# A change to a kernel

A Trainium2 kernel in raw Bass. Each change is traced through the code before it is run; then its result is given, and at the end why.

## The inputs

From the reference program:

~~~python
kernel_name = 'mk_decoder_preln_d2_seqx_r8_ee9d0e'
~~~

The reference program's inputs, by name, type and shape:

~~~text
x: float32 [2, 512, 128]
ctx_1024: float32 [2, 154, 128]
mask_BxSxS2_bk1: bool [2, 512, 154]
L0_attn_w_qkv: float32 [384, 128]
L0_attn_w_proj: float32 [128, 128]
L0_attn_q_norm_w: float32 [8]
L0_attn_k_norm_w: float32 [8]
L0_xattn_Wq: float32 [128, 1024]
L0_xattn_Wk: float32 [128, 1024]
L0_xattn_Wv: float32 [128, 1024]
L0_xattn_Wo: float32 [1024, 128]
L0_xattn_bo: float32 [128]
L0_ffn_ln1_w: float32 [128]
L0_ffn_c_attn_w: float32 [128, 384]
L0_ffn_c_proj_w: float32 [128, 128]
L0_ffn_ln2_w: float32 [128]
L0_ffn_router_w: float32 [128, 8]
L0_ffn_w1: float32 [128, 2048]
L0_ffn_w2: float32 [2048, 128]
L1_xattn_Wq: float32 [128, 128]
L1_xattn_bq: float32 [128]
L1_xattn_Wk: float32 [128, 128]
L1_xattn_bk: float32 [128]
L1_xattn_Wv: float32 [128, 128]
L1_xattn_bv: float32 [128]
L1_ffn_rw1: float32 [128, 128]
L1_ffn_rb1: float32 [128]
L1_ffn_rw2: float32 [128, 8]
L1_ffn_rb2: float32 [8]
L1_ffn_we1: float32 [8, 128, 512]
L1_ffn_be1: float32 [8, 512]
L1_ffn_we2: float32 [8, 512, 128]
L1_ffn_be2: float32 [8, 128]
~~~

## The kernel

This version passes the check below. Parts that the changes do not touch are left out, as marked.

~~~python
from contextlib import ExitStack
import concourse.bass as bass
from concourse import mybir
P = 128
NB = 2
NT = 4
TOK = NT * P
CTX = 154
REM = CTX - P
RP = 32
HC = CTX // 2
H = 16
HD = 8
XD = 64
XC = H * XD // P
NP = H // 2
TERM = 6
SLOT = 64
E = 8
# ... lines 20 to 36 left out
def decoder(nc, a, out):
    with ExitStack() as ctx:
# ... lines 39 to 41 left out
        def sem(name):
            if name not in sems:
                sems[name] = ctx.enter_context(nc.semaphore(name))
            return sems[name]
        bank = [ctx.enter_context(nc.psum_tensor(f"bank{i}", [P, 512], FP)) for i in range(8)]
# ... lines 47 to 90 left out
        qk = sb("qk", [P, 2, NT * H, HD])
        rest = sb("rest", [P, 2, NT * H, HD])
        sq, rope_b = rest, rest
        rms_v = sb("rms_v", [P, 2 * NT * H])
        rms_l = sb("rms_l", [P, 2 * NT * H])
        rms_0 = sb("rms_0", [P, 2 * NT * H])
# ... lines 97 to 100 left out
        qs, ks = (slots[:, i, :].rearrange("p (n c) -> p n c", c=SLOT) for i in range(2))
        v9 = sb("v9", [P, NT, H, 32])
        o_quad = sb("o_quad", [P, TOK])
# ... lines 104 to 108 left out
        rsum = sb("rsum", [P, NT, 4])
        o_tok = sb("o_tok", [P, NT, P])
# ... lines 111 to 144 left out
        def tiles(b):
            return slice(NT * b, NT * b + NT)
        loads = [
# ... lines 148 to 153 left out
            ("qk_w", qk_w[:, 1, :], a["kn"].to_broadcast([P, HD])),
# ... lines 155 to 157 left out
            ("rows", rows[:, 0, :], a["bo"].to_broadcast([P, P])),
            ("rows", rows[:, 1, :], a["ln1"].to_broadcast([P, P])),
            ("rows", rows[:, 2, :], a["ln2"].to_broadcast([P, P])),
            ("rows", rows[:, 3, :], a["bv"].to_broadcast([P, P])),
# ... lines 162 to 172 left out
            ("l1r", rb2[:], a["rb2"].to_broadcast([P, E])),
# ... lines 174 to 178 left out
        for g, _, _ in loads:
            group_size[g] = group_size.get(g, 0) + 16
        def loaded(eng, group):
            eng.wait_ge(sem(f"load_{group}"), group_size[group])
        x_stored = sem("x_stored")
        z_ready = sem("z_ready")
        x_added = sem("x_added")
        zT_full = sem("zT_full")
        zT_ready = sem("zT_ready")
        setup = sem("setup")
        log_in, log_out = sem("log_in"), sem("log_out")
        zeroed = sem("zeroed")
        pre_full, pre_done = sem("pre_full"), sem("pre_done")
        qkv_bank = [bank[i] for i in (1, 2, 3, 0)]
# ... lines 193 to 196 left out
        def _(sp):
            for group, dst, src in loads:
                if group == "moe1":
                    sp.wait_ge(x_added, 4)
                sp.dma_start(dst, src).then_inc(sem(f"load_{group}"), 16)
            out_v = out.rearrange("b (t p) c -> p (b t) c", p=P)
            for b in range(NB):
                sp.wait_ge(x_added, 12 + b + 1)
                sp.dma_start(out_v[:, tiles(b), :], x[:, tiles(b), :]).then_inc(x_stored, 16)
            sp.wait_ge(x_stored, 16 * NB)
        @block.tensor
        def _(pe):
            mm, tr = nc.tensor.matmul, nc.tensor.transpose
            def context(part):
                some = CONTEXT_PARTS[part]
                for i in some:
                    if i >= 4:
                        pe.wait_ge(pre_done, i - 3)
                    o = context_bank(i)
                    kind, b, c = CONTEXT[i]
                    at = b * CTX
                    by_head = wv_x.rearrange("p (c h d) -> p c h d", h=2, d=XD)
                    if kind == "keys":
                        loaded(pe, "ctx")
                        loaded(pe, "wk_x")
                        last = mm(o[:, 0:CTX], wk_x[:, c * P:c * P + P], ctxT[:, at:at + CTX],
                                  start=True, stop=True)
                    elif kind == "values":
                        loaded(pe, "wv_x")
                        last = mm(o[:], ctxT[:, at:at + P], wv_x[:, 512 * c:512 * c + 512],
                                  start=True, stop=True)
                    elif kind == "rest":
                        for h in range(2):
                            last = mm(o[RP * h:RP * h + REM, :], ctxT[:, at + P:at + CTX], by_head[:, :, h, :],
                                      start=True, stop=True)
                    elif kind == "keys1":
                        loaded(pe, "l1kv")
                        last = mm(o[:, 0:CTX], wq_l1[:, 1, :], ctxT[:, at:at + CTX], start=True, stop=True)
                    else:
                        last = mm(o[0:HC, 0:P], ctxT[:, at + c * HC:at + c * HC + HC], wq_l1[:, 2, :],
                                  start=True, stop=True)
                    last.then_inc(pre_full, 1)
            def turn_z(s, b):
                pe.wait_ge(z_ready, 2 * s + b + 1)
                for t in range(NT):
                    last = tr(bank[0][:, t * P:t * P + P], z[:, NT * b + t, :], ident)
                last.then_inc(zT_full, 1)
            def transpose_z(s, b):
                turn_z(s, b)
                pe.wait_ge(zT_ready, zt_index(s, b) + 1)
            def project_qkv(s, b):
                n = 0 if s == 0 else 1
                S = lambda name: sem(f"a{s}_{name}")
                pe.wait_ge(zT_ready, zt_index(s, b) + 1)
                loaded(pe, "att0" if s == 0 else "att2")
                if b == 1:
                    pe.wait_ge(S("max_done"), 8 * NP)
                for t in range(NT):
                    mm(qkv_bank[t][:, 0:3 * P], zT[:, b, t * P:t * P + P], w_qkv[n][:],
                       start=True, stop=True).then_inc(S("qkv_full"), 1)
            def causal_attention(s, b):
                n = 0 if s == 0 else 1
                S = lambda name: sem(f"a{s}_{name}")
                if b == 0:
                    if s == 2:
                        pe.wait_ge(x_added, 2 * s)
# ... lines 263 to 269 stand in the diff
                    pe.wait_ge(pre_done, len(CONTEXT))
                    pe.wait_ge(setup, 1)
                    pe.wait_ge(zeroed, 2)
                def turn_qk(u):
                    g = NP * b + u
                    if u == 0:
                        pe.wait_ge(S("parts_ready"), 3 * (b + 1))
                    elif u < 3:
                        pe.wait_ge(S("qk_turned"), g)
                    else:
                        pe.wait_ge(S("qm_turned"), g - 1)
                    for j, src in enumerate((qs, ks)):
                        for t in range(NT):
                            at, to = t * H + 2 * u, j * TOK + t * P
                            last = tr(bank[0][:].bitcast(BF)[:, to:to + P],
                                      src[:, at:at + 2, :].rearrange("p h c -> p (h c)"), ident_bf[:])
                    last.then_inc(S("qk_full"), 1)
                def turn_qm(u):
                    g = NP * b + u
                    pe.wait_ge(S("max_ready"), g + 1)
                    pe.wait_ge(S("qk_turned"), NP * b + min(max(u + 2, 3), NP))
                    for t in range(NT):
                        at = t * H + 2 * u
                        last = tr(bank[0][:].bitcast(BF)[:, t * P:t * P + P],
                                  qs[:, at:at + 2, :].rearrange("p h c -> p (h c)"), ident_bf[:])
                    last.then_inc(S("qm_full"), 1)
                def raw_scores(u, some):
                    g = NP * b + u
# ... lines 298 to 307 left out
                def scores(u, c):
                    g = NP * b + u
# ... lines 310 to 313 left out
                    for j, at in CHUNKS[c % 3]:
                        k0, w = (1 + c // 3) * TOK + j * P, (NT - j) * P
                        mm(o[:, at:at + w], qkT[:, g % 3, k0:k0 + P], qmT[:, g % 2, j * P:TOK],
                           start=True, stop=False)
                        last = mm(o[:, at:at + P], ident_bf[:], causalT_bf[:], start=False, stop=True)
                    last.then_inc(S("scores_full"), 1)
                def values(u, j):
                    g = NP * b + u
                    if j == 0:
                        if u % 2 == 0 and u:
                            pe.wait_ge(S("o_done"), g // 2)
                        if u == 0 and b:
                            pe.wait_ge(x_added, 2 * s + b)
                        pe.wait_ge(S("pT_ready"), 6 * (g + 1))
                    w = (NT - j) * P
                    for hh in range(2):
                        quarter = 32 * (2 * (u % 2) + hh)
                        last = mm(bank[7][quarter:quarter + 32, j * P:TOK], v9[:, j, 2 * u + hh, :],
                                  pT[:, g % 2, hh, PT_AT[j]:PT_AT[j] + w], start=(j == 0), stop=(j == NT - 1))
                    if j == NT - 1:
                        last.then_inc(S("o_full"), 1)
                def turn_outputs(u):
                    pe.wait_ge(S("quad_ready"), (NP * b + u + 1) // 2)
                    for t in range(NT):
                        last = tr(bank[7][:, t * P:t * P + P], o_quad[:, t * P:t * P + P], ident)
                    last.then_inc(S("quad_full"), 1)
                turn_qk(0)
                raw_scores(0, range(3))
                turn_qk(1)
                raw_scores(0, range(3, 8))
                turn_qk(2)
                raw_scores(1, range(2))
                turn_qm(0)
# ... lines 347 to 352 stand in the diff
                        if u + 1 < NP and c < 4:
                            raw_scores(u + 1, (4 + c,))
                        if u + 2 < NP and c >= 3:
                            raw_scores(u + 2, (c - 3,))
                        if u >= 2 and u % 2 and c == 1:
                            turn_outputs(u - 2)
                        if u:
                            for j in value_steps[c]:
# ... lines 361 to 374 stand in the diff
                pe.wait_ge(S("o_done"), NP // 2 * (b + 1))
                for t in range(NT):
                    last = tr(bank[4][:, t * P:t * P + P], o_tok[:, t, :], ident)
                last.then_inc(S("oT_full"), 1)
                loaded(pe, "proj0" if s == 0 else "att2")
                pe.wait_ge(S("oT_ready"), b + 1)
                for t in range(NT):
                    last = mm(bank[7][:, t * P:t * P + P], oT[:, t * P:t * P + P], w_proj[n][:],
                              start=True, stop=True)
                last.then_inc(S("proj_full"), 1)
            def cross_attention(b):
                S = lambda name: sem(f"x_{name}")
                transpose_z(1, b)
                loaded(pe, "wq_x")
                pe.wait_ge(x_added, 2 + b)
# ... lines 390 to 406 left out
                def transposes(i):
# ... lines 408 to 415 left out
                    for hh in range(2):
                        at = (2 * (g % 2) + hh) * P
                        last = tr(o[:, at:at + P], xp[:, g % 4, hh, 0:P], ident)
# ... lines 419 to 422 left out
                def values(c, part):
# ... lines 424 to 431 left out
                    else:
                        pe.wait_ge(S("rT_ready"), g + 1)
                        mm(bank[7][:], vr[:, b, c, :], xrT[:, g % 2, :], start=False, stop=True,
                           skip_group_check=True).then_inc(S("o_full"), 1)
# ... lines 436 to 452 left out
            def experts(s):
                n, fc = (0, F0) if s == 3 else (1, F1)
                S = lambda name: sem(f"m{s}_{name}")
# ... lines 456 to 459 left out
                def logits(b):
# ... lines 461 to 464 left out
                    src, w = (zT[:, b, :], router) if s == 3 else (rT, rw2)
                    for t in range(NT):
                        last = mm(bank[1][:, t * E:t * E + E], src[:, t * P:t * P + P], w[:],
# ... lines 468 to 494 left out
                def second_bias(b):
# ... lines 496 to 498 left out
                    else:
                        pe.wait_ge(x_added, 2 * s + b)
# ... lines 501 to 504 left out
                pe.wait_ge(x_added, 2 * s)
# ... lines 506 to 526 left out
            def divergence_attention():
                S = lambda name: sem(f"d_{name}")
                pe.wait_ge(x_added, 8)
# ... lines 530 to 555 left out
                for b in range(NB):
# ... lines 557 to 561 left out
                    last.then_inc(S("o_full"), 1)
            def cross_attention_1():
                S = lambda name: sem(f"c_{name}")
                for b in range(NB):
                    transpose_z(5, b)
                    pe.wait_ge(x_added, 8 + b + 1)
# ... lines 568 to 582 left out
                for b in range(NB):
# ... lines 584 to 590 left out
                    last.then_inc(S("o_full"), 1)
            context(0)
            pe.wait_ge(pre_done, CONTEXT_PARTS[1][0])
            loaded(pe, "con")
            for b in range(NB):
                causal_attention(0, b)
            for b in range(NB):
                cross_attention(b)
            for b in range(NB):
                causal_attention(2, b)
# ... lines 601 to 605 left out
        def _(act):
            af = nc.scalar.activation
            own = sem("act_own")
            own_n = [0]
            def link(ins):
                own_n[0] += 1
                ins.then_inc(own, 1)
                act.wait_ge(own, own_n[0])
# ... lines 614 to 616 left out
            def layer_norm():
                norms[0] += 1
                act.wait_ge(log_in, norms[0])
                link(af(ln_log[:], ln_var[:], ACT.Ln))
                af(ln_r0[:], ln_log[:], ACT.Exp, scale=-0.5).then_inc(log_out, 1)
            def copy_zT(s, b):
                act.wait_ge(zT_full, zt_index(s, b) + 1)
                nc.scalar.copy(zT[:, b, :], bank[0][:]).then_inc(zT_ready, 1)
            def context(part):
                for i in CONTEXT_PARTS[part]:
                    act.wait_ge(pre_full, i + 1)
                    o = context_bank(i)
                    kind, b, c = CONTEXT[i]
                    if kind == "keys":
                        last = nc.scalar.copy(kTx[:, b, c, :], o[:, 0:CTX])
                    elif kind == "values":
                        last = nc.scalar.copy(vx[:, b, 8 * c:8 * c + 8, :], o[:].rearrange("p (h d) -> p h d", d=XD))
                    elif kind == "rest":
                        for h in range(2):
                            rows_h = slice(RP * h, RP * h + REM)
                            last = nc.scalar.copy(vr[rows_h, b, :, XD * h:XD * h + XD],
                                                  o[rows_h, :].rearrange("p (c d) -> p c d", d=XD))
                    elif kind == "keys1":
                        loaded(act, "cols")
                        last = af(k1T[:, b, :], o[:, 0:CTX], ACT.Identity, bias=bk)
# ... lines 642 to 682 stand in the diff
                    if part == 0:
                        act.wait_ge(S("qk_full"), g + 1)
                        nc.scalar.copy(qkT[:, g % 3, 0:TOK], o[:, 0:TOK])
                        return
                    r = slice(SLOT * (part - 1), SLOT * part)
                    last = nc.scalar.copy(qkT[r, g % 3, part * TOK:part * TOK + TOK], o[r, TOK:2 * TOK])
                    if part == 2:
                        last.then_inc(S("qk_turned"), 1)
                def copy_qmT(u):
                    g = NP * b + u
                    act.wait_ge(S("qm_full"), g + 1)
                    nc.scalar.copy(qmT[:, g % 2, :], bank[0][:].bitcast(BF)[:, 0:TOK]).then_inc(S("qm_turned"), 1)
                for u in range(3):
                    for part in range(3):
                        copy_qkT(u, part)
                copy_qmT(0)
                for u in range(NP):
# ... lines 700 to 705 stand in the diff
                        at, w = TOK * (c % 3), TOK if c % 3 < 2 else TOK // 2
                        af(pT[:, g % 2, c // 3, at:at + w], bank[4 + m % 3][:, 0:w], ACT.Exp)\
                            .then_inc(S("pT_ready"), 1)
                        if u and u + 2 < NP and c < 3:
                            copy_qkT(u + 2, c)
                        if b == 1 and u == NORM_UNIT and c == 0:
# ... lines 712 to 721 stand in the diff
                S = lambda name: sem(f"x_{name}")
                copy_zT(1, b)
                for c in range(XC):
                    act.wait_ge(S("q_full"), XC * b + c + 1)
                    nc.scalar.copy(qTx[:, c, :], bank[c % 2][:]).then_inc(S("q_ready"), 1)
                n = XC * NT
                def exps(i):
                    g = n * b + i
                    act.wait_ge(S("max_done"), g + 1)
                    if g >= 4:
                        act.wait_ge(S("rT_full"), g - 3)
                    for hh in range(2):
                        last = af(xp[:, g % 4, hh, 0:CTX], xs[:, g % 2, hh, :], ACT.Exp,
                                  bias=xneg[:, g % 2, hh:hh + 1], scale=-1.0,
                                  accum_out=xsum[:, g % 4, hh:hh + 1])
                    last.then_inc(S("p_ready"), 1)
                def copy_pT(k):
                    g = n // 2 * b + k
                    act.wait_ge(S("pT_full"), g + 1)
                    if g >= 4:
                        act.wait_ge(S("o_full"), g // 2 - 1)
                    at = g % 2 * 2 * P
                    nc.scalar.copy(xpT[:, g // 2 % 2, :, at:at + 2 * P].rearrange("p h (t q) -> p t h q", t=2),
# ... lines 745 to 751 left out
            def experts(s):
                fc = F0 if s == 3 else F1
                S = lambda name: sem(f"m{s}_{name}")
                def router_input(b):
                    if s == 6:
                        act.wait_ge(S("r_full"), b + 1)
                        af(rT[:], bank[0][:], ACT.Silu, bias=rb1).then_inc(S("r_ready"), 1)
                def exp_logits(b):
                    act.wait_ge(S("gate_in"), b + 1)
                    af(g_e[:], logit[:], ACT.Exp).then_inc(S("gate_out"), 1)
                copy_zT(s, 0)
                router_input(0)
                exp_logits(0)
                for g in range(NB * E):
                    for c in range(fc):
# ... lines 767 to 771 left out
                        if s == 3:
                            ins = af(hT[:, m % 8, :], bank[2 + m % 4][:], ACT.Gelu)
                        else:
                            ins = af(hT[:, m % 8, :], bank[2 + m % 4][:], ACT.Silu, bias=be1[:, f:f + 1])
                        ins.then_inc(S("h_ready"), 1)
                    if g == 0:
                        copy_zT(s, 1)
# ... lines 779 to 782 left out
                    if s == 6 and g % E == BIAS_STEP:
                        act.wait_ge(S("gT_full"), g // E + 1)
                        nc.scalar.copy(gateT[:], bank[0][0:E, :]).then_inc(S("gT_ready"), 1)
# ... lines 786 to 791 left out
            def divergence_attention():
                S = lambda name: sem(f"d_{name}")
                for b in range(NB):
                    act.wait_ge(S("max_ready"), b + 1)
                    for t in range(NT):
                        ins = af(a_scr[b][:, t, :], z[:, NT * b + t, :], ACT.Exp, bias=a_max[:, b, t:t + 1],
                                 accum_out=a_sum[:, b, t:t + 1])
                    link(ins)
                    af(a_log[:, b, :], a_sum[:, b, :], ACT.Ln).then_inc(S("log_ready"), 1)
                for b in range(NB):
                    act.wait_ge(S("nb_ready"), b + 1)
                    for t in range(NT):
                        af(a_p[b][:, t, :], z[:, NT * b + t, :], ACT.Exp, bias=a_nb[:, b, t:t + 1])\
                            .then_inc(S("p_ready"), 1)
                for b in range(NB):
                    act.wait_ge(S("t_full"), 2 * b + 1)
                    nc.scalar.copy(a_pT[b], bank[6 if b else 0][:]).then_inc(S("t_ready"), 1)
                    act.wait_ge(S("t_full"), 2 * b + 2)
                    nc.scalar.copy(a_lpT[b], bank[7 if b else 1][:]).then_inc(S("t_ready"), 1)
                for b in range(NB):
                    act.wait_ge(S("ent_ready"), b + 1)
                    for t in range(NT):
                        act.wait_ge(S("s_full"), NT * b + t + 1)
                        af(b_p[b][:, t, :], bank[2 + t][:], ACT.Exp, bias=a_nent[:, b, t:t + 1],
                           accum_out=b_sum[:, b, t:t + 1]).then_inc(S("e_ready"), 1)
                for b in range(NB):
                    for t in range(NT):
                        act.wait_ge(S("eT_full"), NT * b + t + 1)
                        nc.scalar.copy(b_pT[b][:, t, :], bank[6 * b + t % 2][:]).then_inc(S("eT_ready"), 1)
            def cross_attention_1():
                S = lambda name: sem(f"c_{name}")
                def queries(b):
                    copy_zT(5, b)
                    act.wait_ge(S("q_full"), b + 1)
                    af(q1T[b], bank[6 if b else 1][:], ACT.Identity, bias=bq).then_inc(S("q_ready"), 1)
                queries(0)
                layer_norm()
                for b in range(NB):
# ... lines 830 to 832 left out
                    for t in range(NT):
                        af(b_p[b][:, t, 0:CTX], bank[2 + 2 * b + t // 2][:, t % 2 * CTX:t % 2 * CTX + CTX], ACT.Exp,
                           bias=c_neg[:, b, t:t + 1], scale=L1X_SCALE, accum_out=b_sum[:, b, t:t + 1])\
                            .then_inc(S("p_ready"), 1)
                for b in range(NB):
                    for i in range(2):
                        act.wait_ge(S("pT_full"), 2 * b + i + 1)
                        nc.scalar.copy(b_pT[b][0:HC, i, :], bank[2 + 2 * b + i][0:HC, :]).then_inc(S("pT_ready"), 1)
            use_log_exp()
            layer_norm()
            context(0)
            layer_norm()
            for b in range(NB):
                causal_attention(0, b)
# ... lines 847 to 851 left out
            for b in range(NB):
                causal_attention(2, b)
# ... lines 854 to 862 left out
        def _(pool):
            nc.gpsimd.memset(v9[:, :, :, HD + 1:32], 0.0)
            nc.gpsimd.memset(v9[:, :, :, HD:HD + 1], 1.0)
            nc.gpsimd.memset(vr, 0.0)
            nc.gpsimd.memset(qs[:, :, TERM * HD:SLOT], 0.0)
            nc.gpsimd.memset(ks[:, :, TERM * HD + 2:SLOT], 0.0)
            nc.gpsimd.memset(ks[:, :, TERM * HD:TERM * HD + 2], 1.0).then_inc(zeroed, 1)
            pool.wait_ge(zeroed, 1)
# ... lines 871 to 873 left out
            last.then_inc(zeroed, 1)
            for g in range(NB * XC * NT):
                pool.wait_ge(sem("x_rs_ready"), g + 1)
                nc.gpsimd.tensor_tensor(xq[:, g % 4, :, 0:REM], xp[:, g % 4, :, P:CTX],
                                        xrs[:, g % 4, :].unsqueeze(2).to_broadcast([P, 2, REM]), ALU.mult)
                p = xp[:, g % 4, :, 0:P]
                nc.gpsimd.tensor_tensor(p, p, xrs[:, g % 4, :].unsqueeze(2).to_broadcast([P, 2, P]), ALU.mult)\
                    .then_inc(sem("x_p_normed"), 1)
        @block.vector
        def _(dve):
            v = nc.vector
            own = sem("dve_own")
            own_n = [0]
            def link(ins):
                own_n[0] += 1
                ins.then_inc(own, 1)
                dve.wait_ge(own, own_n[0])
            norms = [0]
            def inverse_root(r, r0, var, tmp):
                link(v.tensor_tensor(tmp, r0, r0, ALU.mult))
                link(v.tensor_tensor(tmp, tmp, var, ALU.mult))
                link(v.tensor_scalar(tmp, tmp, -0.5, 1.5, ALU.mult, ALU.add))
                link(v.tensor_tensor(r, r0, tmp, ALU.mult))
            def layer_norm(b, src, dst, weight=None, done=None):
                norms[0] += 1
                for t in range(NT):
                    ins = v.bn_stats(ln_stats[:, t, :], src[:, NT * b + t, :])
                link(ins)
                for t in range(NT):
                    ins = v.bn_aggr(ln_mv[:, t, :], ln_stats[:, t, :])
                link(ins)
                v.tensor_scalar(ln_var[:], ln_mv[:, :, 1], EPS_LN, None, ALU.add).then_inc(log_in, 1)
# ... lines 906 to 908 left out
                for t in range(NT):
                    ins = v.tensor_scalar(dst[:, NT * b + t, :], src[:, NT * b + t, :], ln_mv[:, t, 0:1],
                                          ln_r[:, t:t + 1], ALU.subtract, ALU.mult)
                if weight is not None:
                    link(ins)
                    d = dst[:, tiles(b), :]
                    ins = v.tensor_tensor(d, d, weight.unsqueeze(1).to_broadcast([P, NT, P]), ALU.mult)
                if done is None:
                    link(ins)
                else:
                    ins.then_inc(done, 1)
# ... lines 920 to 928 left out
            def make_constants():
# ... lines 930 to 932 left out
                loaded(dve, "qk_w")
                link(v.tensor_scalar(qk_w[:, 0, :], qk_w[:, 0, :], SELF_SCALE, None, ALU.mult))
                half = HD // 2
                for i in range(2):
                    v.tensor_tensor(rope_c[:, i], cos, qk_w[:, i, :].unsqueeze(1).to_broadcast([P, NT, HD]),
                                    ALU.mult)
                    for h in range(2):
                        link(v.tensor_tensor(
# ... lines 941 to 947 stand in the diff
                    rows_t = slice(t * H, t * H + H)
# ... lines 949 to 974 stand in the diff
                    v.tensor_scalar(rms_v[:], rms_v[:], 1.0 / HD, EPS_RMS, ALU.mult, ALU.add)\
                        .then_inc(S("rms_in"), 1)
                    dve.wait_ge(S("rms_in"), b + 1)
# ... lines 978 to 983 stand in the diff
                            sh = slice(half * h, half * h + half)
                            so = slice(half - half * h, HD - half * h)
                            link(v.tensor_tensor(
                                rope_b[:, i, :, sh].rearrange("p (t h) d -> p t h d", t=NT),
                                qk[:, i, :, so].rearrange("p (t h) d -> p t h d", t=NT),
                                rope_s[:, i, :, sh].unsqueeze(2).to_broadcast([P, NT, H, half]), ALU.mult))
                        q_i = qk[:, i].rearrange("p (t h) d -> p t h d", t=NT)
# ... lines 991 to 1010 stand in the diff
                    dve.wait_ge(S("raw_full"), n_item + 1)
                    if n_item >= 2:
                        dve.wait_ge(S("max_done"), n_item - 1)
                    hh, t = i % 2, i // 2
                    w = (t + 1) * P
                    v.tensor_tensor_reduce(s_scr[:, i % 2, 0:w], bank[1 + n_item % 3][:, 0:w], causal[:, TOK - w:TOK],
                                           1.0, LOWEST, ALU.add, ALU.max, top[:, g % 2, t, hh:hh + 1])\
                        .then_inc(S("max_done"), 1)
                    if i < 7:
                        return
                    dve.wait_ge(S("max_done"), 8 * (g + 1))
                    q_t = qs.rearrange("p (t h) c -> p t h c", t=NT)[:, :, 2 * u:2 * u + 2, :]
                    link(v.tensor_scalar(q_t[:, :, :, TERM * HD], top[:, g % 2], -1.0, None, ALU.mult))
# ... lines 1024 to 1039 stand in the diff
                for u in range(NP):
# ... lines 1041 to 1058 stand in the diff
                S = lambda name: sem(f"x_{name}")
                n = XC * NT
                if b == 0:
                    loaded(dve, "mask")
                    loaded(dve, "rows")
                    dve.wait_ge(pre_done, len(CONTEXT))
                    for vb in range(NB):
                        for h in range(2):
                            ins = v.tensor_tensor(v1[:, vb, h, :], v1[:, vb, h, :], bv_row[0:HC, :], ALU.add)
                    v.memset(xq, 0.0)
                    link(v.tensor_scalar(mask[:], mask8[:], LOWEST, None, ALU.mult))
                def maxima(i):
# ... lines 1071 to 1075 left out
                    for hh in range(2):
                        ins = v.tensor_tensor_reduce(xs[:, g % 2, hh, :], bank[2 * (g % 2) + hh][:, 0:CTX],
                                                     mask[:, NT * b + t, :], -X_SCALE, -LOWEST, ALU.add,
                                                     ALU.min, xneg[:, g % 2, hh:hh + 1])
                    ins.then_inc(S("max_done"), 1)
                def invert(i):
                    g = n * b + i
                    dve.wait_ge(S("p_ready"), g + 1)
                    v.reciprocal(xrs[:, g % 4, :], xsum[:, g % 4, :]).then_inc(S("rs_ready"), 1)
                def copy_rT(c):
                    g = XC * b + c
                    dve.wait_ge(S("rT_full"), NT * (g + 1))
                    if g >= 2:
                        dve.wait_ge(S("o_full"), g - 1)
                    v.tensor_copy(xrT[:, g % 2, :], bank[6][0:2 * RP, :]).then_inc(S("rT_ready"), 1)
                def copy_oT(c):
                    g = XC * b + c
                    dve.wait_ge(S("o_full"), g + 1)
# ... lines 1094 to 1105 left out
                xb = x[:, tiles(b), :]
                loaded(dve, "rows")
                link(v.tensor_tensor(xb, xb, bo.unsqueeze(1).to_broadcast([P, NT, P]), ALU.add))
                dve.wait_ge(S("proj_full"), b + 1)
                v.tensor_tensor(xb, xb, bank[7][:].rearrange("p (t c) -> p t c", t=NT), ALU.add)\
                    .then_inc(x_added, 1)
                dve.wait_ge(x_added, 2 + b + 1)
            def gate_logits(s, b):
                S = lambda name: sem(f"m{s}_{name}")
                dve.wait_ge(S("logit_full"), b + 1)
                src = bank[1][:, 0:NT * E].rearrange("p (t e) -> p t e", t=NT)
                if s == 3:
                    link(v.tensor_copy(logit[:], src))
                else:
                    loaded(dve, "l1r")
                    link(v.tensor_tensor(logit[:], src, rb2[:].unsqueeze(1).to_broadcast([P, NT, E]), ALU.add))
                link(v.tensor_reduce(g_max[:], logit[:], AX, ALU.max))
                v.tensor_tensor(logit[:], logit[:], g_max[:].unsqueeze(2).to_broadcast([P, NT, E]), ALU.subtract)\
                    .then_inc(S("gate_in"), 1)
            def gates(s, b):
                S = lambda name: sem(f"m{s}_{name}")
                dve.wait_ge(S("gate_in"), b + 1)
                dve.wait_ge(S("gate_out"), b + 1)
                if s == 3:
                    link(v.tensor_reduce(g_sum[:], g_e[:], AX, ALU.add))
                    link(v.reciprocal(g_sum[:], g_sum[:]))
                    link(v.tensor_tensor(g_e[:], g_e[:], g_sum[:].unsqueeze(2).to_broadcast([P, NT, E]), ALU.mult))
                by = g_e if s == 3 else logit
                for t in range(NT):
                    mine = by[:, t, :].unsqueeze(2).to_broadcast([P, E, E])
                    others = by[:, t, :].unsqueeze(1).to_broadcast([P, E, E])
# ... lines 1137 to 1139 left out
                    ins = v.tensor_tensor(ge, ge, tri, ALU.mult)
                link(ins)
                link(v.tensor_tensor(g_cmp[:], g_cmp[:], g_eq[:], ALU.add))
                link(v.tensor_reduce(g_rank[:], g_cmp[:], AX, ALU.add))
                ge = g_e[:].rearrange("p t e -> p (t e)")
                link(v.scalar_tensor_tensor(ge, g_rank[:], 1.5, ge, ALU.is_lt, ALU.mult))
                link(v.tensor_reduce(g_sum[:], g_e[:], AX, ALU.add))
                link(v.reciprocal(g_sum[:], g_sum[:]))
                v.tensor_tensor(gate[:, b], g_e[:], g_sum[:].unsqueeze(2).to_broadcast([P, NT, E]), ALU.mult)\
                    .then_inc(S("gate_ready"), 1)
                dve.wait_ge(S("gate_ready"), b + 1)
            def experts(s):
                S = lambda name: sem(f"m{s}_{name}")
# ... lines 1153 to 1156 left out
                for g in range(NB * E):
                    b, e = divmod(g, E)
                    dve.wait_ge(S("e_full"), g + 1)
                    for t in range(NT):
                        dst = total[:, NT * b + t, :]
                        ins = v.scalar_tensor_tensor(dst, bank[6 + g % 2][:, t * P:t * P + P], gate[:, b, t, e:e + 1],
                                                     dst, ALU.mult, ALU.add)
                    ins.then_inc(S("e_done"), 1)
# ... lines 1165 to 1173 left out
                    v.tensor_tensor(xb, xb, tb, ALU.add).then_inc(x_added, 1)
                    dve.wait_ge(x_added, 2 * s + b + 1)
                    if s == 3:
                        next_input(4, b)
            def divergence_attention():
                S = lambda name: sem(f"d_{name}")
# ... lines 1180 to 1192 left out
                for b in range(NB):
                    dve.wait_ge(S("lp_ready"), NT * (b + 1))
                    dve.wait_ge(S("p_ready"), NT * (b + 1))
                    for t in range(NT):
                        ins = v.tensor_tensor_reduce(a_scr[b][:, t, :], a_p[b][:, t, :], a_lp[b][:, t, :], 1.0, 0.0,
# ... lines 1198 to 1206 left out
            def add_normed(s, b, full, o):
                dve.wait_ge(full, b + 1)
                for t in range(NT):
                    xt = x[:, NT * b + t, :]
                    ins = v.scalar_tensor_tensor(xt, o[:, t * P:t * P + P], b_rs[:, b, t:t + 1], xt,
                                                 ALU.mult, ALU.add)
                ins.then_inc(x_added, 1)
                dve.wait_ge(x_added, 2 * s + b + 1)
                next_input(s + 1, b)
            def cross_attention_1():
                S = lambda name: sem(f"c_{name}")
                for b in range(NB):
                    dve.wait_ge(S("s_full"), b + 1)
                    for i in range(2):
                        ins = v.tensor_reduce(c_max[:, b, 2 * i:2 * i + 2], bank[2 + 2 * b + i][:, 0:2 * CTX]
# ... lines 1222 to 1234 left out
            dve.wait_ge(zeroed, 2)
# ... lines 1236 to 1256 left out
def kernel(**inputs):
# ... lines 1258 to 1277 left out
    ins = {
# ... lines 1279 to 1302 left out
~~~

## The check

Each version is built for the chip and then run in the instruction-level simulator with its race detector on. The run must end, and the outputs must be finite and agree with the reference within bounds. A version can fail by a data race, a semaphore race, a deadlock, NaN or inf, wrong values, a read of memory that it has not written, or a refusal by the build. The simulator fills memory that was never written with NaN and refuses most reads of bytes that still belong to an earlier tile.

## Change 1, to the kernel above

~~~diff
--- before.py
+++ after.py
@@ -263,7 +263,7 @@
                     turn_z(s, 0)
                     project_qkv(s, 0)
                 pe.wait_ge(S("v_ready"), b + 1)
-                pe.wait_ge(S("qk_copied"), 2 * (b + 1))
+                pe.wait_ge(S("v_copied"), b + 1)
                 if s == 0 and b == 0:
                     context(1)
                     context(2)
@@ -347,6 +347,8 @@
                 raw_scores(1, range(2, 4))
                 for u in range(NP):
                     pe.wait_ge(S("qm_turned"), NP * b + u + 1)
+                    if u == NP - 1 and b == 0:
+                        turn_z(s, 1)
                     value_steps = VALUES_AFTER_EVEN if u % 2 else VALUES_AFTER_ODD
                     for c in range(6):
                         scores(u, c)
@@ -361,14 +363,12 @@
                                 values(u - 1, j)
                         if c == 4 and u + 1 < NP:
                             turn_qm(u + 1)
-                        if c == 1 and u == NP - 1 and b == 0:
-                            turn_z(s, 1)
+                        if u == NP - 1 and b == 0 and c == 2:
+                            project_qkv(s, 1)
                     if u + 2 < NP:
                         raw_scores(u + 2, (3,))
                     if u + 3 < NP:
                         turn_qk(u + 3)
-                if b == 0:
-                    project_qkv(s, 1)
                 for j in range(NT):
                     values(NP - 1, j)
                 turn_outputs(NP - 1)
@@ -642,41 +642,52 @@
                     else:
                         last = nc.scalar.copy(v1[:, b, c, :], o[0:HC, 0:P])
                     last.then_inc(pre_done, 1)
-            def copy_qkv(s, b):
+            def copy_qk(s, b):
                 S = lambda name: sem(f"a{s}_{name}")
-                act.wait_ge(zeroed, 2)
                 for t in range(2):
                     act.wait_ge(S("qkv_full"), NT * b + t + 1)
                     rows_t = slice(t * H, t * H + H)
                     src = qkv_bank[t][:, 0:3 * P].rearrange("p (j h d) -> p j h d", j=3, h=H)
                     af(qk[:, 0, rows_t, :], src[:, 0], ACT.Copy, scale=1.0 if s == 0 else SELF_SCALE)
-                    nc.scalar.copy(qk[:, 1, rows_t, :], src[:, 1])
-                    if b and t == 0:
-                        act.wait_ge(S("o_full"), NP)
-                    nc.scalar.copy(v9[:, t, :, 0:HD], src[:, 2]).then_inc(S("qk_copied"), 1)
+                    nc.scalar.copy(qk[:, 1, rows_t, :], src[:, 1]).then_inc(S("qk_copied"), 1)
+            def copy_v(s, b):
+                S = lambda name: sem(f"a{s}_{name}")
+                if b:
+                    act.wait_ge(S("o_full"), NP)
+                else:
+                    act.wait_ge(zeroed, 2)
+                for t in range(2):
+                    ins = nc.scalar.copy(v9[:, t, :, 0:HD],
+                                         qkv_bank[t][:, 2 * P:3 * P].rearrange("p (h d) -> p h d", h=H))
+                ins.then_inc(S("v_copied"), 1)
+            def inverse_rms(s, b):
+                S = lambda name: sem(f"a{s}_{name}")
+                act.wait_ge(S("rms_in"), b + 1)
+                link(af(rms_l[:], rms_v[:], ACT.Ln))
+                af(rms_0[:], rms_l[:], ACT.Exp, scale=-0.5).then_inc(S("rms_out"), 1)
+            def write_part(i, dst, at, times):
+                n = NT * H
+                src = (qk[:, i] if at == 0 else rest[:, i]).unsqueeze(2).to_broadcast([P, n, times, HD])
+                return nc.scalar.copy(dst[:, :, at:at + times * HD].rearrange("p n (r d) -> p n r d", r=times), src)
+            def first_parts(s, b):
+                act.wait_ge(sem(f"a{s}_qk_ready"), b + 1)
+                write_part(0, qs, 0, 3)
+                write_part(1, ks, 0, 1).then_inc(sem(f"a{s}_part1"), 1)
             def causal_attention(s, b):
                 S = lambda name: sem(f"a{s}_{name}")
                 if b == 0:
                     copy_zT(s, 0)
-                    copy_qkv(s, 0)
-                if s == 0 and b == 0:
-                    context(1)
-                if s == 0:
-                    act.wait_ge(S("rms_in"), b + 1)
-                    link(af(rms_l[:], rms_v[:], ACT.Ln))
-                    af(rms_0[:], rms_l[:], ACT.Exp, scale=-0.5).then_inc(S("rms_out"), 1)
-                if s == 0 and b == 0:
-                    context(2)
-                act.wait_ge(S("qk_ready"), b + 1)
-                n = NT * H
-                def parts(i, dst, at, times):
-                    src = (qk[:, i] if at == 0 else rest[:, i]).unsqueeze(2).to_broadcast([P, n, times, HD])
-                    return nc.scalar.copy(dst[:, :, at:at + times * HD].rearrange("p n (r d) -> p n r d", r=times), src)
-                parts(0, qs, 0, 3)
-                parts(1, ks, 0, 1).then_inc(S("part1"), 1)
+                    copy_qk(s, 0)
+                    copy_v(s, 0)
+                    if s == 0:
+                        context(1)
+                        inverse_rms(s, 0)
+                        context(2)
+                if b == 0 or s == 0:
+                    first_parts(s, b)
                 act.wait_ge(S("rest1"), b + 1)
-                parts(0, qs, 3 * HD, 2)
-                parts(1, ks, HD, 1).then_inc(S("part2"), 1)
+                write_part(0, qs, 3 * HD, 2)
+                write_part(1, ks, HD, 1).then_inc(S("part2"), 1)
                 def copy_qkT(u, part):
                     g = NP * b + u
                     o = bank[0][:].bitcast(BF)
@@ -700,6 +711,8 @@
                     g = NP * b + u
                     if g >= 2:
                         act.wait_ge(S("o_full"), g - 1)
+                    if b == 0 and u == NP - 1:
+                        copy_zT(s, 1)
                     for c in range(6):
                         m = 6 * g + c
                         act.wait_ge(S("scores_full"), m + 1)
@@ -712,10 +725,14 @@
                             layer_norm()
                         if u + 1 < NP and c == 4:
                             copy_qmT(u + 1)
-                        if b == 0 and u == NP - 1 and c == 2:
-                            copy_zT(s, 1)
+                        if b == 0 and u == NP - 1 and c == 4:
+                            copy_qk(s, 1)
                 if b == 0:
-                    copy_qkv(s, 1)
+                    if s == 0:
+                        inverse_rms(s, 1)
+                    else:
+                        first_parts(s, 1)
+                    copy_v(s, 1)
                 act.wait_ge(S("oT_full"), b + 1)
                 nc.scalar.copy(oT[:, :], bank[4][:]).then_inc(S("oT_ready"), 1)
             def cross_attention(b):
@@ -941,7 +958,33 @@
                             rope_s[:, i, :, half * h:half * h + half], sin[:, :, half * h:half * h + half],
                             qk_w[:, i, half - half * h:HD - half * h].unsqueeze(1).to_broadcast([P, NT, half]),
                             ALU.mult))
-            def copy_qkv(s, b):
+            def copy_v(s, b):
+                S = lambda name: sem(f"a{s}_{name}")
+                if b:
+                    dve.wait_ge(S("o_full"), NP)
+                for t in range(2, NT):
+                    ins = v.tensor_copy(v9[:, t, :, 0:HD],
+                                        qkv_bank[t][:, 2 * P:3 * P].rearrange("p (h d) -> p h d", h=H))
+                ins.then_inc(S("v_ready"), 1)
+            def add_projected(s, b):
+                dve.wait_ge(sem(f"a{s}_proj_full"), b + 1)
+                dst = x if s == 0 else y
+                v.tensor_tensor(dst[:, tiles(b), :], dst[:, tiles(b), :],
+                                bank[7][:].rearrange("p (t c) -> p t c", t=NT), ALU.add).then_inc(x_added, 1)
+                dve.wait_ge(x_added, 2 * s + b + 1)
+            def copy_quad(s, b, k):
+                S = lambda name: sem(f"a{s}_{name}")
+                dve.wait_ge(S("o_full"), NP * b + 2 * k + 2)
+                v.tensor_copy(o_quad[:], bank[7][:]).then_inc(S("quad_ready"), 1)
+            def outputs(s, b, k):
+                S = lambda name: sem(f"a{s}_{name}")
+                dve.wait_ge(S("quad_full"), NP // 2 * b + k + 1)
+                o = bank[7][:].rearrange("p (t h d) -> p t h d", t=NT, h=4)
+                link(v.reciprocal(rsum[:], o[:, :, :, HD]))
+                dst = o_tok[:].rearrange("p t (h d) -> p t h d", h=H)[:, :, 4 * k:4 * k + 4, :]
+                v.tensor_tensor(dst, o[:, :, :, 0:HD], rsum[:].unsqueeze(3).to_broadcast([P, NT, 4, HD]),
+                                ALU.mult).then_inc(S("o_done"), 1)
+            def prepare(s, b):
                 S = lambda name: sem(f"a{s}_{name}")
                 for t in range(2, NT):
                     dve.wait_ge(S("qkv_full"), NT * b + t + 1)
@@ -949,26 +992,14 @@
                     src = qkv_bank[t][:, 0:3 * P].rearrange("p (j h d) -> p j h d", j=3, h=H)
                     v.tensor_scalar(qk[:, 0, rows_t, :], src[:, 0], 1.0 if s == 0 else SELF_SCALE, None,
                                     ALU.mult)
-                    v.tensor_copy(qk[:, 1, rows_t, :], src[:, 1])
-                    if b and t == 2:
-                        dve.wait_ge(S("o_full"), NP)
-                    ins = v.tensor_copy(v9[:, t, :, 0:HD], src[:, 2])
-                ins.then_inc(S("v_ready"), 1)
-            def add_projected(s, b):
-                dve.wait_ge(sem(f"a{s}_proj_full"), b + 1)
-                dst = x if s == 0 else y
-                v.tensor_tensor(dst[:, tiles(b), :], dst[:, tiles(b), :],
-                                bank[7][:].rearrange("p (t c) -> p t c", t=NT), ALU.add).then_inc(x_added, 1)
-                dve.wait_ge(x_added, 2 * s + b + 1)
-            def causal_attention(s, b):
-                S = lambda name: sem(f"a{s}_{name}")
-                if b == 0:
-                    copy_qkv(s, 0)
-                dve.wait_ge(S("v_ready"), b + 1)
+                    ins = v.tensor_copy(qk[:, 1, rows_t, :], src[:, 1])
+                link(ins)
                 dve.wait_ge(S("qk_copied"), 2 * (b + 1))
                 n = NT * H
                 both = qk[:].rearrange("p i n d -> p (i n) d")
                 link(v.memset(qs[:, :, TERM * HD:TERM * HD + 2], 0.0))
+                if s == 2:
+                    dve.sem_inc(S("qk_ready"), 1)
                 if s == 0:
                     link(v.tensor_tensor(sq[:].rearrange("p i n d -> p (i n) d"), both, both, ALU.mult))
                     link(v.tensor_reduce(rms_v[:], sq[:].rearrange("p i n d -> p (i n) d"), AX, ALU.add))
@@ -978,6 +1009,11 @@
                     dve.wait_ge(S("rms_out"), b + 1)
                     inverse_root(rms_l[:], rms_0[:], rms_v[:], rms_t[:])
                     link(v.tensor_tensor(both, both, rms_l[:].unsqueeze(2).to_broadcast([P, 2 * n, HD]), ALU.mult))
+                if b == 1:
+                    copy_quad(s, 0, NP // 2 - 1)
+                    outputs(s, 0, NP // 2 - 1)
+                copy_v(s, b)
+                if s == 0:
                     half = HD // 2
                     for i in range(2):
                         for h in range(2):
@@ -991,20 +1027,24 @@
                         link(v.tensor_tensor(q_i, q_i, rope_c[:, i].unsqueeze(2).to_broadcast([P, NT, H, HD]),
                                              ALU.mult))
                     link(v.tensor_tensor(both, both, rope_b[:].rearrange("p i n d -> p (i n) d"), ALU.add))
-                dve.sem_inc(S("qk_ready"), 1)
-                if b == 1:
-                    add_projected(s, 0)
+                    dve.sem_inc(S("qk_ready"), 1)
                 dve.wait_ge(S("part1"), b + 1)
                 v.tensor_tensor(rest[:, 0], qk[:, 0], qs[:, :, 0:HD], ALU.subtract)
                 v.tensor_tensor(rest[:, 1], qk[:, 1], ks[:, :, 0:HD], ALU.subtract)\
                     .then_inc(S("rest1"), 1)
                 dve.wait_ge(S("rest1"), b + 1)
+                if b == 1:
+                    add_projected(s, 0)
                 dve.wait_ge(S("part2"), b + 1)
                 v.tensor_tensor(qs[:, :, 5 * HD:6 * HD], rest[:, 0], qs[:, :, 3 * HD:4 * HD], ALU.subtract)\
                     .then_inc(S("parts_ready"), 1)
                 v.tensor_tensor(ks[:, :, 2 * HD:3 * HD], rest[:, 1], ks[:, :, HD:2 * HD], ALU.subtract)
                 v.tensor_copy(ks[:, :, 3 * HD:5 * HD], ks[:, :, 0:2 * HD]).then_inc(S("parts_ready"), 1)
                 v.tensor_copy(ks[:, :, 5 * HD:6 * HD], ks[:, :, 0:HD]).then_inc(S("parts_ready"), 1)
+            def causal_attention(s, b):
+                S = lambda name: sem(f"a{s}_{name}")
+                if b == 0:
+                    prepare(s, 0)
                 def maximum(n_item):
                     g, i = divmod(n_item, 8)
                     u = g % NP
@@ -1024,16 +1064,6 @@
                     v.scalar_tensor_tensor(q_t[:, :, :, TERM * HD + 1], top[:, g % 2], -1.0,
                                            q_t[:, :, :, TERM * HD], ALU.mult, ALU.subtract)\
                         .then_inc(S("max_ready"), 1)
-                def copy_quad(k):
-                    dve.wait_ge(S("o_full"), NP * b + 2 * k + 2)
-                    v.tensor_copy(o_quad[:], bank[7][:]).then_inc(S("quad_ready"), 1)
-                def outputs(k):
-                    dve.wait_ge(S("quad_full"), NP // 2 * b + k + 1)
-                    o = bank[7][:].rearrange("p (t h d) -> p t h d", t=NT, h=4)
-                    link(v.reciprocal(rsum[:], o[:, :, :, HD]))
-                    dst = o_tok[:].rearrange("p t (h d) -> p t h d", h=H)[:, :, 4 * k:4 * k + 4, :]
-                    v.tensor_tensor(dst, o[:, :, :, 0:HD], rsum[:].unsqueeze(3).to_broadcast([P, NT, 4, HD]),
-                                    ALU.mult).then_inc(S("o_done"), 1)
                 first, end = 8 * NP * b, 8 * NP * (b + 1)
                 for n_item in range(first, first + 12):
                     maximum(n_item)
@@ -1041,18 +1071,18 @@
                     if b == 1 and u == NORM_UNIT:
                         next_input(s + 1, 0)
                     if u >= 2 and u % 2:
-                        copy_quad(u // 2 - 1)
+                        copy_quad(s, b, u // 2 - 1)
                     for n_item in range(first + 12 + 8 * u, min(first + 20 + 8 * u, end)):
                         maximum(n_item)
                         if u >= 2 and u % 2 and n_item == first + 13 + 8 * u:
-                            outputs(u // 2 - 1)
+                            outputs(s, b, u // 2 - 1)
                     if u == NP - 1:
-                        outputs(u // 2 - 1)
-                copy_quad(NP // 2 - 1)
-                outputs(NP // 2 - 1)
+                        outputs(s, b, u // 2 - 1)
                 if b == 0:
-                    copy_qkv(s, 1)
+                    prepare(s, 1)
                 else:
+                    copy_quad(s, 1, NP // 2 - 1)
+                    outputs(s, 1, NP // 2 - 1)
                     add_projected(s, 1)
                     next_input(s + 1, 1)
             def cross_attention(b):
~~~

### Trace

1. Hunks in order.
 - PE, start of `causal_attention`: the wait on `qk_copied` at `2 * (b + 1)` becomes `v_copied` at `b + 1`. `v_ready` stays.
 - PE, unit loop: `turn_z(s, 1)` (bank 0, `zT_full`) moves to the top of u = 7. `project_qkv(s, 1)` (banks 1, 2, 3, 0) moves into c == 2 of u = 7.
 - ACT: `copy_qkv` is split into `copy_qk` (`qk`, `qk_copied`) and `copy_v` (`v9`, `v_copied`). `inverse_rms`, `write_part` and `first_parts` are factored out, and the order for b = 0 is rewritten.
 - ACT, unit loop: `copy_zT(s, 1)` goes to the top of u = 7 and `copy_qk(s, 1)` to c == 4. After the loop come `inverse_rms` or `first_parts`, then `copy_v`.
 - DVE: `copy_qkv` becomes `copy_v` and `prepare`. `copy_quad` and `outputs` take (s, b, k). `copy_v` sits after the RMS scaling, `add_projected(s, 0)` after `rest1`, and the `qk_ready` increment for s = 2 comes early.
 - DVE, `causal_attention`: the last quad of b = 0 is handled inside `prepare(s, 1)`.

2. PE, u = 7, b = 0. Is bank 0 free when `turn_z(s, 1)` writes it? PE has passed `pe.wait_ge(S("qm_turned"), NP * b + u + 1)`, that is 8. ACT increments that after copying bank 0 for unit 7. `turn_qm(7)` itself waited for `qk_turned` 8, so no `qkT` copy is outstanding either. Bank 0 is free.

3. `project_qkv(s, 1)` at c == 2 waits for `zT_ready` and for `max_done` 64. DVE's maxima are items 0..11 before the loop, then 12 + 8u up to 20 + 8u capped at 64. u = 0 gives 12..19, u = 3 gives 36..43, u = 6 gives 60..63, u = 7 gives none. So 64 is reached without anything from u = 7, and banks 1 to 3 are read out by then. Bank 0 was copied to `zT` before `zT_ready`. There is no conflict on banks 0 to 3.

4. ACT `copy_qk(s, 1)` at u = 7, c == 4 waits for `qkv_full` 5 and 6. PE issues those at c == 2 and needs from ACT's unit 7 only `copy_zT`, which now stands ahead of that unit's exponentials. No cycle arises there. It writes `qk` rows of tiles 0 and 1 while DVE writes those of tiles 2 and 3, which are disjoint. `qk_copied` rises by 2 per batch, matching `2 * (b + 1)`.

5. `prepare(s, 1)` clears `qs` columns 48 and 49. Could PE still be reading `qs` in `turn_qm(7)`? DVE has waited for `qkv_full` 8, incremented by matmuls issued after `turn_qm(7)`. The Trainium skill's TensorE page says matmuls start and complete in program order, so that read is over.

6. Batch 1's V copies: ACT waits `o_full` 8 and DVE waits `o_full` 8 before overwriting `v9`, so `values(7)` of batch 0 is finished. `values(7)` needs `pT_ready` 48, which ACT produces before its `copy_v`. Then `v_ready` 2 and `v_copied` 2 hold PE back from banks 0 to 3 until all V reads end. This holds.

7. Tail of batch 0: for s = 0, DVE waits `rms_out` 2 before `copy_quad(s, 0, 3)`. ACT runs `inverse_rms(s, 1)` after its last exponential and before `copy_v` and the `oT_full` wait, so nothing there depends on the quad. PE then gets `quad_ready` 4 and `o_done` 4, and ACT gets `oT_full` 1. `add_projected(s, 0)` waits for `proj_full` 1, which needs `oT_ready` 1; ACT gives that before `causal_attention(s, 1)`. The second batch is live.

8. For s = 2, `qk_ready` is raised after the linked copies, after the `qk_copied` wait and after the linked memset. `first_parts(2, 1)` runs at the end of ACT's batch 0 and is skipped in batch 1. The `part1` and `qk_ready` counts stay at one per batch.

9. Now the first batch, s = 0, b = 0, where `context(1)` stands between other steps. The order on each engine:
 - PE: `turn_z(s, 0)`, `project_qkv(s, 0)`, then `pe.wait_ge(S("v_ready"), b + 1)` = 1, `pe.wait_ge(S("v_copied"), b + 1)` = 1, and only then `context(1)` and `context(2)`.
 - ACT: `copy_zT(s, 0)`, `copy_qk(s, 0)`, `copy_v(s, 0)`, then `context(1)`, `inverse_rms(s, 0)`, `context(2)`.
 - DVE `prepare(0, 0)`: copies of tiles 2 and 3, `qk_copied` 2, memset, the squares and their reduction, `rms_in` to 1, `dve.wait_ge(S("rms_out"), b + 1)` = 1, scaling, and only then `copy_v(s, b)`, which raises `v_ready`.

10. Who raises `rms_out` to 1? Only ACT's `inverse_rms`: `af(rms_0[:], rms_l[:], ACT.Exp, scale=-0.5).then_inc(S("rms_out"), 1)`. ACT reaches it after `context(1)`, whose first line per item is `act.wait_ge(pre_full, i + 1)`. Does part 1 hold any items, and could part 0 have covered them? The list is in left-out lines, but `pe.wait_ge(pre_done, CONTEXT_PARTS[1][0])` indexes its first element, so it is not empty. That wait also comes just after PE's `context(0)` and shows that part 0 supplies the items before that index. The `pre_full` increment for item `CONTEXT_PARTS[1][0]` therefore comes from PE's `context(1)`.

11. Following the chain with values: PE waits for `v_ready` ≥ 1 before `context(1)`. DVE raises `v_ready` only after `rms_out` ≥ 1. ACT raises `rms_out` only after `context(1)`, which needs `pre_full` from PE's `context(1)`. That is a closed ring of three engines. Could another increment of `v_ready` break it? The only one is `ins.then_inc(S("v_ready"), 1)` in DVE's `copy_v`, called once per batch. In the earlier code `v_ready` rose in DVE's `copy_qkv`, before any RMS work, so `context(1)` on PE could start while ACT waited there. The move of the V copies behind `rms_out` removes that.

12. Does queue depth or timing help? These are semaphore waits in each engine's in-order stream, so none of the three gets past its wait on any schedule. ACT's `copy_v(0, 0)` does raise `v_copied` to 1, which lets only the second PE wait through. Batch 1 has no context work, which is why step 7 stayed live.

13. Forecast: the accesses checked in the reordered overlap are held by waits, but the first causal layer stops in batch 0, with PE on `v_ready`, DVE on `rms_out` and ACT on `pre_full`. It is met before any of the later moved code runs and does not depend on the schedule. A deadlock is expected.

Verdict before the run: it deadlocks (chance of passing: 3 in 100).

### Result

The version deadlocked.

~~~text
DeadlockException: Deadlock detected!
simulate(): machine quiescent with 41 timeline(s) still parked — deadlock:
  core 0 I-134: parked on SemWait { wait: SyncWait { sync_type: semaphore, id: 131, ant_name: Some("a0_v_ready"), wait_mode: sem_ge_imm, wait_value: Some(1), wait_reg: None }, receive_overhead_ns: 12 }
  core 0 I-4226: parked on SemWait { wait: SyncWait { sync_type: semaphore, id: 109, ant_name: Some("pre_full"), wait_mode: sem_ge_imm, wait_value: Some(9), wait_reg: None }, receive_overhead_ns: 8 }
  core 0 I-5784: parked on SemWait { wait: SyncWait { sync_type: semaphore, id: 237, ant_name: Some("x_rs_ready"), wait_mode: sem_ge_imm, wait_value: Some(1), wait_reg: None }, receive_overhead_ns: 35 }
[cut]
~~~

## Trying a fix

Steps 9 to 11 found it: `a0_v_ready` 1 is PE's wait before `context(1)`, and `pre_full` 9 is ACT's wait for item 8 inside it. DVE's `rms_out` wait, closing the ring, is in the cut part. Batch 0's `v_ready` must not depend on `rms_out`.

~~~diff
--- before.py
+++ after.py
@@ -995,4 +995,6 @@
                     ins = v.tensor_copy(qk[:, 1, rows_t, :], src[:, 1])
                 link(ins)
+                if b == 0:
+                    copy_v(s, 0)
                 dve.wait_ge(S("qk_copied"), 2 * (b + 1))
                 n = NT * H
@@ -1013,5 +1015,5 @@
                     copy_quad(s, 0, NP // 2 - 1)
                     outputs(s, 0, NP // 2 - 1)
-                copy_v(s, b)
+                    copy_v(s, 1)
                 if s == 0:
                     half = HD // 2
~~~

DVE now raises `v_ready` to 1 right after its tile copies, so PE can enter `context(1)` while DVE works on the squares, as in the passing kernel. Each batch still raises `v_ready` once, and batch 1 keeps its late V copies behind `o_full`. The remaining risk is a second fault in the reordered overlap that the deadlock hid; the waits of steps 2 to 8 appear to hold there. Chance of passing: 88 in 100.

The patched version passed the check.

The run confirms that batch 0 no longer deadlocks and that the batch 1 overlap passes; the patched version was not run on a chip. The patch cures the ring. It gives up only batch 0's V copies behind the RMS scaling. Putting `inverse_rms(s, 0)` ahead of `context(1)` on ACT is another place to mend, untested here. That DVE's `rms_out` wait is in the cut part is inferred, not shown.

## Why change 1 failed

The rule comes from the code: in-order waits that no increment can meet. In the kernel before the change, DVE's `copy_qkv(s, 0)` raised the semaphore before any RMS work, which protected the same PE and ACT order. The Trainium skill's page on debugging hangs lists an unsatisfiable set of semaphore waits as a usual cause of a kernel hang, so a chip would hang too (not run).

The trace in hindsight. Steps 9 to 11 decided it, and they hold. Recounted: `max_done` 8 × 8 = 64 with items 60..63 last at u = 6, `qm_turned` 8, `pT_ready` 6 × 8 = 48, `qkv_full` 5 and 6 on ACT and 8 on DVE.

Step 10 inferred from `CONTEXT_PARTS[1][0]` that part 1 has items and part 0 supplies those before; the list is left out. The wait for `pre_full` ≥ 9 agrees with it: item 8 never came. Steps 2 to 8, on the later overlap, were not reached by the failing run; the patched version keeps that overlap and passed, in the simulator only. The trace named no second fault, and none showed.

To carry over. When a copy that raises a semaphore is moved behind another engine's reply, follow what that engine must finish before replying, and check that none of it stands behind a wait for that same semaphore. Do this for the first batch on its own where it carries extra work, as `context(1)` does here.
